# A change to a kernel

A Trainium2 kernel in raw Bass. Each change is traced through the code before it is run; then its result is given, and at the end why.

## The inputs

The reference program's inputs, by name, type and shape:

~~~text
x: float32 [16, 128, 128]
ctx_1024: float32 [16, 128, 128]
L0_xattn_Wq: float32 [128, 128]
L0_xattn_bq: float32 [128]
L0_xattn_Wk: float32 [128, 128]
L0_xattn_bk: float32 [128]
L0_xattn_Wv: float32 [128, 128]
L0_xattn_bv: float32 [128]
L0_xattn_Wo: float32 [128, 128]
L0_xattn_bo: float32 [128]
L0_ffn_Wqkv: float32 [6, 128, 3072]
L0_ffn_q_scale: float32 [6, 64]
L0_ffn_k_scale: float32 [6, 64]
L0_ffn_Wo: float32 [6, 1024, 128]
L0_ffn_ln_g: float32 [6, 128]
L0_ffn_ln_b: float32 [6, 128]
L0_ffn_W1: float32 [6, 128, 682]
L0_ffn_b1: float32 [6, 682]
L0_ffn_W2: float32 [6, 341, 128]
L0_ffn_b2: float32 [6, 128]
L1_xattn_Wq_c: float32 [128, 128]
L1_xattn_bq_c: float32 [128]
L1_xattn_Wk_s: float32 [128, 128]
L1_xattn_bk_s: float32 [128]
L1_xattn_Wv_s: float32 [128, 128]
L1_xattn_bv_s: float32 [128]
L1_xattn_Wq_s: float32 [128, 128]
L1_xattn_bq_s: float32 [128]
L1_xattn_Wk_c: float32 [128, 128]
L1_xattn_bk_c: float32 [128]
L1_xattn_Wv_c: float32 [128, 128]
L1_xattn_bv_c: float32 [128]
L1_xattn_Wg: float32 [128, 256]
L1_xattn_bg: float32 [128]
L1_ffn_wqkv: float32 [2, 128, 1536]
L1_ffn_q_scale: float32 [2, 64]
L1_ffn_k_scale: float32 [2, 64]
L1_ffn_wo: float32 [2, 512, 128]
L1_ffn_ln_g: float32 [2, 128]
L1_ffn_ln_b: float32 [2, 128]
L1_ffn_w1: float32 [2, 128, 682]
L1_ffn_b1: float32 [2, 682]
L1_ffn_w2: float32 [2, 341, 128]
L1_ffn_b2: float32 [2, 128]
~~~

## The kernel

This version passes the check below. Parts that the changes do not touch are left out, as marked.

~~~python
from contextlib import ExitStack
import numpy as np
import concourse.bass as bass
from concourse import mybir
ALU = mybir.AluOpType
ACT = mybir.ActivationFunctionType
F32 = mybir.dt.float32
I32 = mybir.dt.int32
BF16 = mybir.dt.bfloat16
AX = mybir.AxisListType
P = 128
NB = 16
# ... lines 13 to 16 left out
DH = 64
# ... lines 18 to 20 left out
EPS = 1e-5
QK_SCALE = 8.0
MAGIC = float(0x5F3759DF)
MASKED = -1e30
# ... lines 25 to 29 left out
def rotary_constants(window):
# ... lines 31 to 36 left out
    scale = base[None, :] ** power[:, None]
    two = lambda a: np.concatenate([a, a], -1)
    cos, sin, scale = two(np.cos(freqs)), np.sin(freqs), two(scale)
    sin = np.concatenate([-sin, sin], -1)
    return [a.astype(np.float32) for a in (QK_SCALE * cos * scale, QK_SCALE * sin * scale, cos / scale, sin / scale)]
# ... lines 42 to 50 left out
def build(nc, A, out):
# ... lines 52 to 59 left out
    with ExitStack() as ctx:
        sb = lambda name, shape, dt=F32: ctx.enter_context(nc.sbuf_tensor(name, shape, dt))
        sem = lambda name: ctx.enter_context(nc.semaphore(name))
        bank = [ctx.enter_context(nc.psum_tensor(f"bank{i}", [P, BLK], F32)) for i in range(8)]
# ... lines 64 to 87 left out
        yb = sb("yb", [P, 7])
# ... lines 89 to 91 left out
        arena = sb("arena", [P, 49 * BLK])
# ... lines 93 to 106 left out
        y_d, y_e, y_m = slot(32)[:, 0:256], slot(33)[:, 0:256], slot(34)[:, 0:256]
# ... lines 108 to 114 left out
        rs = [[slot(8 * i + 4 * c + 2) for c in range(2)] for i in range(2)]
        sq = [[slot(8 * i + 4 * c + 3) for c in range(2)] for i in range(2)]
        v_s = [slot(16 + i) for i in range(2)]
        q_t = [slot(18 + i) for i in range(2)]
        k_t = [slot(20 + i) for i in range(2)]
        pb = [[[slot(22 + 4 * i + 2 * g + j) for j in range(2)] for g in range(2)] for i in range(2)]
        pbt = [[slot(30 + 2 * i + g) for g in range(2)] for i in range(2)]
        vb = [slot(24 + 4 * i) for i in range(2)]
        o_t = [slot(34 + i) for i in range(2)]
        fcen, fsq, fxn = slot(36), slot(37), slot(38)
        ftok = quads(fcen)
        gl = [slot(39 + c) for c in range(3)]
        hid = [slot(42 + c) for c in range(3)]
        fx = sb("fx", [P, 4, P])
        fx_f = fx[:].rearrange("p b t -> p (b t)")
        ss = sb("ss", [P, 2, 2 * HU])
        ny = [sb(f"ny{i}", [P, 2, 2 * HU]) for i in range(2)]
        n_s, n_b, n_c = (sb(f"n_{n}", [P, 2, 2 * HU])[:] for n in "sbc")
        rnorm = [sb(f"rnorm{i}", [P, 2, 2 * HU]) for i in range(2)]
        amx = [sb(f"amx{i}", [P, 2, HU]) for i in range(2)]
        asum = [sb(f"asum{i}", [P, 2, HU]) for i in range(2)]
        ainv = [sb(f"ainv{i}", [P, 2, HU]) for i in range(2)]
        fy = [sb(f"fy{i}", [P, 4]) for i in range(3)]
        f_st = sb("f_st", [P, 4, 6])
        f_mv = sb("f_mv", [P, 4, 2])
        f_s, f_b, f_c = (sb(f"f_{n}", [P, 4])[:] for n in "sbc")
# ... lines 141 to 147 stand in the diff
        lt_y = [sb(f"lt_y{i}", [P, NB]) for i in range(2)]
        lt_a = sb("lt_a", [P, NB])
        lt_b = sb("lt_b", [P, NB])
        ld_c, ld_xw, ld_yw = sem("ld_c"), sem("ld_xw"), sem("ld_yw")
        ld_x = [sem(f"ld_x{k}") for k in range(NBLK)]
        ld_qkv, ld_rot, ld_wo, ld_ff = sem("ld_qkv"), sem("ld_rot"), sem("ld_wo"), sem("ld_ff")
        c_pool = sem("c_pool")
        io_ps, io_dve, in_act = sem("io_ps"), sem("io_dve"), sem("in_act")
        out_st = sem("out_st")
        LN = {n: sem("ln_" + n) for n in "mean cen sq var bc xn".split()}
        ln_rsqrt = sem("ln_rsqrt")
        FF = {n: sem("ff_" + n) for n in "x in tok st mv rstd bc xn aff up ge gelu hid y z outer".split()}
        XP = {n: sem("xp_" + n) for n in "p act dve".split()}
        V_READY, Q_READY, K_READY, BQ_READY, BO_READY, MASKS_READY = (1, 2, 5, 7), (3, 4, 6, 8), (2, 3, 4, 5), 1, 6, 13
        YP = {n: sem("yp_" + n) for n in "w we q1 q2 qk1 qk2 v ve s sm ex sc pt pte o oe di x1 g ge gt".split()}
        X0 = {n: sem("x0_" + n) for n in "km vm s mx0 mx1 mx2 mx3 ex0 ex1 ex2 ex3 pt0 pt1 pt2 pt3 pe0 pe1 pe2 pe3 vs n y res".split()}
        UNIT = "v ve aq ak mq mk qt kt qte kte o oe y res".split()
        BANK = "mx ex ri dv pt pte".split()
        AT = {n: [sem(f"at_{n}{i}") for i in range(2)] for n in UNIT}
        AT["hs"] = [[sem(f"at_hs{i}{j}") for j in range(2)] for i in range(2)]
        AT.update({n: sem("at_" + n) for n in "q k rq rk sqq sqk ssq ssk s".split()})
        AG = {n: [[sem(f"at_{n}{i}{g}") for g in range(2)] for i in range(2)] for n in BANK}
        vd = [sem(f"at_vd{i}") for i in range(2)]
        nt, rot_done = sem("nt"), sem("rot_done")
        PHASES = [dict(net=0, lo=0, hi=96, per_layer=16, layer0=0, depth=6, inner=1024, pre="L0_ffn_",
                       Wqkv="Wqkv", Wo="Wo", W1="W1", W2="W2"),
# ... lines 174 to 186 left out
        def at(eng, sem_, n):
            if n > 0:
                eng.wait_ge(sem_, n)
# ... lines 190 to 202 left out
        def inverse_root(k, s_, b_, c_, y0, y1, last):
            if k == 1:
                return nc.vector.tensor_scalar(y0.bitcast(I32), s_.bitcast(I32), -0.5, MAGIC, ALU.mult, ALU.add)
            if k in (2, 6):
                return nc.vector.tensor_tensor(b_, y0 if k == 2 else y1, s_, ALU.mult)
            if k == 3:
                return nc.vector.tensor_tensor(c_, b_, y0, ALU.mult)
            if k == 4:
                return nc.vector.scalar_tensor_tensor(out=b_, in0=c_, scalar=P1, in1=c_, op0=ALU.add, op1=ALU.mult)
            if k == 5:
                return nc.vector.scalar_tensor_tensor(out=y1, in0=b_, scalar=P0, in1=y0, op0=ALU.add, op1=ALU.mult)
            if k == 7:
                return nc.vector.scalar_tensor_tensor(out=c_, in0=b_, scalar=-0.5 * P2 ** 3, in1=y1, op0=ALU.mult, op1=ALU.mult)
            return nc.vector.scalar_tensor_tensor(out=last, in0=c_, scalar=1.5 * P2, in1=y1, op0=ALU.add, op1=ALU.mult)
# ... lines 217 to 239 left out
        def rsqrt(dve, i, before, var_sem, T, o, b0, b1_, at_):
            c = slice(b0, b1_)
            if i == 0:
                dve.wait_ge(var_sem, before + 1)
                var = bank[o][:, at_:at_ + 2 * (b1_ - b0)].rearrange("p (b a) -> p b a", a=2)[:, :, 0]
                nc.vector.tensor_scalar(lt_s[:, c], var, EPS, None, ALU.add).then_inc(T, 1)
                return
            dve.wait_ge(T, before * RSQ + i)
            ins = inverse_root(i, lt_s[:, c], lt_a[:, c], lt_b[:, c], lt_y[0][:, c], lt_y[1][:, c], rstd[:, c])
            ins.then_inc(T, 1)
        def dve_normalise(dve, m, k, o, dst):
            b = slice(k * BLK, (k + 1) * BLK)
            dve.wait_ge(LN["bc"], m * 4 + (k + 1))
            nc.vector.tensor_tensor(dst[:, b], cen[:, b], bank[o][:], ALU.mult).then_inc(LN["xn"], 1)
# ... lines 254 to 274 left out
        def g_normalise(dve, n, k, o):
            dve.wait_ge(LN["bc"], NBLK + n + 1)
            nc.vector.tensor_tensor(group(z, k), g_cen[n % 2], bank[o][:], ALU.mult).then_inc(LN["xn"], 1)
        batch = lambda a, b: a.rearrange("p (b t) -> p b t", b=NB)[:, b, :]
        def x_exponents(act, t, b):
            if t % 2 == 0:
                act.wait_ge(X0["mx%d" % t], b + 1)
                at(act, X0["pt%d" % t], b - 1)
                for r in range(4):
                    ins = nc.scalar.activation(x_p[t][b % 2][:, r, :], bank4[t][:, r, :], ACT.Exp,
                                               bias=x_mx[b % 2][:, 4 * t + r:4 * t + r + 1])
            else:
                act.wait_ge(X0["mx%d" % t], 2 * b + 2)
                ins = nc.scalar.activation(x_p[t][b % 2], x_p[t][b % 2], ACT.Exp)
            ins.then_inc(X0["ex%d" % t], 1)
# ... lines 290 to 305 left out
        def _(sp):
# ... lines 307 to 450 left out
            for i, n in enumerate(names):
                sp.dma_start(yw_in[:, i, :], A["L1_xattn_" + n]).then_inc(ld_yw, 16)
                sp.dma_start(yb[:, i:i + 1], col(A["L1_xattn_b" + n[1:]])).then_inc(ld_yw, 16)
            sp.dma_start(yw_in[:, 6:8, :], A["L1_xattn_Wg"].rearrange("o (a i) -> o a i", a=2)).then_inc(ld_yw, 16)
            sp.dma_start(yb[:, 6:7], col(A["L1_xattn_bg"])).then_inc(ld_yw, 16)
# ... lines 456 to 475 left out
        def _(pe):
# ... lines 477 to 577 left out
            def pe_phase(ph):
# ... lines 579 to 616 left out
                def scores_all(i, p):
                    if p == 0:
                        pe.wait_ge(YP["we"], 2)
# ... lines 620 to 712 left out
                def ff_gate(f, c, s):
# ... lines 714 to 717 left out
                    at(pe, FF["ge"], 3 * f + c)
                    nc.tensor.matmul(bank[2][0:w, :], w1[f // 4 % 2][:, HID + o:HID + o + w], fxn, start=True, stop=True
                                     ).then_inc(FF["up"], 1)
                def ff_up(f, c, s):
                    o, w = CH[c]
                    if c == 0:
                        pe.wait_ge(FF["ge"], 3 * f + 3)
# ... lines 725 to 740 left out
                        pe.wait_ge(LN["xn"], NBLK + n)
                        pe.wait_ge(X0["res"], 4 * n + 4)
                        g_mean(pe, n, n, 2)
                    if s % 2 == 1 and slot_ == 2:
                        g_var(pe, n, n, 2)
                    if s % 2 == 0 and slot_ == 0:
                        g_broadcast(pe, n, n, 2)
                def feed_forward_0(s, slot_):
                    if 1 <= s < 7:
                        group_norm(s, slot_)
                    c, f, before = ff_phase(ph, s)
                    if c == 0 and before >= 0 and slot_ == 1:
                        ff_down(before, s)
                    if c == 1 and f >= 0 and slot_ == 0:
                        ff_channels(f)
                    if 0 <= group_in(s) < 23 and slot_ == 3:
                        ff_tokens(group_in(s))
                    if c == 1 and f >= 0 and slot_ in (1, 2):
                        ff_gate(f, slot_ - 1, s)
                    if c == 2 and f >= 0 and slot_ == 0:
                        ff_gate(f, 2, s)
                    if c == 2 and f >= 0 and slot_ == 2:
                        ff_up(f, 0, s)
                    if c == 3 and f >= 0 and slot_ < 2:
                        ff_up(f, 1 + slot_, s)
                def group_norm_1(s, slot_):
# ... lines 767 to 773 stand in the diff
                    if slot_ == 3:
                        g_broadcast(pe, n, n - 8, 2)
                def feed_forward_1(s, slot_):
                    if s - lo in (1, 3):
                        group_norm_1(s, slot_)
                    c, f, before = ff_phase(ph, s)
                    if c == 0 and f >= 0 and slot_ == 0:
                        ff_mean(f, s)
                    if c == 0 and before >= 0 and slot_ == 1:
                        ff_down(before, s)
                    if c == 0 and f >= 0 and slot_ == 2:
                        ff_var(f)
                    if c == 0 and f >= 0 and slot_ == 3:
                        ff_broadcast(f, s)
                    if c == 0 and f >= 0 and slot_ == 4:
                        ff_gate(f, 0, s)
                    if c == 1 and f >= 0 and slot_ < 2:
                        ff_gate(f, 1 + slot_, s)
                    if c == 1 and f >= 0 and slot_ >= 2:
                        ff_up(f, slot_ - 2, s)
                def step_0(s):
                    if live(s):
                        if live(s - 1):
                            at(pe, AT["sqk"], un(1, s - 1))
                        else:
                            pe.wait_ge(X0["mx1"], 2 * NB)
# ... lines 800 to 808 left out
                    if live(s - 2):
                        if live(s - 3):
                            at(pe, AT["oe"][0], s - 2)
                        elif live(s - 4):
# ... lines 813 to 820 left out
                    if live(s - 1):
                        if live(s - 2):
                            at(pe, AT["qte"][1], s - 1)
                        elif live(s - 3):
# ... lines 825 to 857 left out
                    if live(s - 1):
                        if live(s - 3):
                            at(pe, AT["oe"][1], s - 2)
                        elif live(s - 2):
# ... lines 862 to 887 left out
                    if live(s - 2):
# ... lines 889 to 891 left out
                        elif live(s - 3):
# ... lines 893 to 898 left out
                def step_1(s):
# ... lines 900 to 903 left out
                    if live(s - 2):
                        if live(s - 3):
                            at(pe, AT["oe"][1], s - 2)
                        elif live(s - 4):
# ... lines 908 to 914 left out
                    if live(s - 1):
                        if live(s - 2):
                            at(pe, AG["pte"][0][0], nth(0, s - 2))
                        elif live(s - 3):
# ... lines 919 to 922 left out
                        elif live(s - 3):
# ... lines 924 to 1037 left out
            def y_gate(p):
                pe.wait_ge(YP["oe"], 2 * p + 2)
                at(pe, YP["ge"], p)
                if p == 0:
                    pe.wait_ge(LN["xn"], NBLK + 7)
                for a in range(2):
                    mm = nc.tensor.matmul(bank[6][:, 0:256], yw[:, 6 + a, :], y_o[p % 2][:, 256 * a:256 * a + 256], start=a == 0, stop=a == 1)
                mm.then_inc(YP["g"], 1)
# ... lines 1046 to 1095 left out
            def tail(project_out):
# ... lines 1097 to 1106 left out
                pe.wait_ge(FF["ge"], 3 * 30 + 1)
# ... lines 1108 to 1135 left out
            def between(s, part):
# ... lines 1137 to 1142 left out
                if (s, part) == (2, 1):
                    ff0(100, 0)
                    pe.wait_ge(FF["outer"], 3)
                    g_mean(pe, 6, 2, 6)
                if (s, part) == (2, 2):
                    g_var(pe, 6, 2, 6)
                    ff0(100, 1)
                if (s, part) == (3, 0):
                    g_broadcast(pe, 6, 2, 6)
                    ff0(100, 2)
                if (s, part) == (3, 1):
                    ff0(101, 0)
                if (s, part) == (4, 0):
                    ff0(101, 2)
                if s == 4 and part > 0:
                    ff0(102, part - 1)
                if (s, part) == (5, 0):
                    ff0(103, 1)
                if (s, part) == (5, 1):
                    pe.wait_ge(FF["outer"], 4)
                    g_mean(pe, 7, 3, 2)
                if (s, part) == (5, 2):
                    g_var(pe, 7, 3, 2)
                if (s, part) == (6, 1):
                    g_broadcast(pe, 7, 3, 2)
                if s in (7, 9):
# ... lines 1169 to 1175 stand in the diff
                    if part == 2:
                        g_broadcast(pe, n, n - 8, 2)
            def y_step(s):
                new, second, third, fourth = (y_pair(s - d) for d in range(4))
                between(s, 0)
                if new >= 0:
                    y_second_projections(new)
                if second >= 0:
                    y_scores(second)
                if fourth >= 0:
                    y_gate(fourth)
                between(s, 1)
                if third >= 0:
                    y_probs(third)
                if second >= 0:
                    y_values_in(second)
                if new >= 0:
                    y_first_projections(new)
                if third >= 0:
                    y_outputs(third)
                between(s, 2)
            turn_tokens(0)
            turn_tokens(1)
            pe.wait_ge(c_pool, 1)
            first_mean(0, 4)
            pe.wait_ge(ld_xw, 8 * 16)
# ... lines 1202 to 1260 left out
        def _(act):
# ... lines 1262 to 1268 left out
            def context(k):
                act.wait_ge(io_ps, 2 * k + 2)
                nc.scalar.activation(group(ctx_t, k), bank[1 + 2 * (k % 2)][:], ACT.Copy).then_inc(in_act, 1)
            def x_values_in(k, n, o):
                act.wait_ge(XP["p"], n)
                nc.scalar.activation(group(x_v, k), bank[o][:], ACT.Copy).then_inc(XP["act"], 1)
            def x_queries(k, n, o):
                act.wait_ge(XP["p"], n)
                act.wait_ge(XP["dve"], BQ_READY)
                nc.scalar.activation(group(x_q, k), bank[o][:], ACT.Identity, bias=xbq[:, 0:1], scale=float(1 / np.sqrt(XD))
                                     ).then_inc(XP["act"], 1)
            def masks():
                act.wait_ge(ld_c, 80)
                nc.scalar.activation(ident_b[:], ident[:], ACT.Copy).then_inc(XP["act"], 1)
                for n in range(2):
                    for a in range(2):
                        w = DH if n == 0 else P
                        o = 2 * DH * n + w * a
                        nc.scalar.activation(mask_b[n][:, a], mask_f[:, o:o + w].unsqueeze(1).to_broadcast([P, 4, w]), ACT.Copy
                                             ).then_inc(XP["act"], 1)
            def x_probs(t, b):
                act.wait_ge(X0["pt%d" % t], b + 1)
                at(act, X0["vs"], b)
                nc.scalar.activation(x_pt[t], bank4[4 + t % 2], ACT.Copy).then_inc(X0["pe%d" % t], 1)
# ... lines 1293 to 1305 left out
                    x_exponents(act, 1, s - 1)
                if live(s):
                    x_exponents(act, 3, s)
            context(0)
            act_square(act, 0, 0)
            x_values_in(0, 2, 6)
            context(1)
            act_square(act, 0, 1)
            context(2)
            x_values_in(1, 4, 6)
            context(3)
            x_queries(0, 5, 1)
            act_square(act, 0, 2)
            act_square(act, 0, 3)
            x_step(0)
            x_queries(1, 6, 7)
            x_values_in(2, 8, 5)
            x_queries(2, 9, 6)
            x_step(1)
            x_values_in(3, 11, 6)
            x_queries(3, 12, 7)
            masks()
            for s in range(2, NB + 2):
                x_step(s)
            def gate_weights():
                act.wait_ge(ld_yw, 14 * 16)
# ... lines 1332 to 1338 stand in the diff
                def square(i, p, c):
                    act.wait_ge(AT["rk" if c else "rq"], un(i, p))
                    at(act, AT["ssk" if c else "ssq"], un(i, p - 1))
                    nc.scalar.activation(sq[i][c], bank[c][:], ACT.Square).then_inc(AT["sqk" if c else "sqq"], 1)
                def turned(i, p, c):
                    act.wait_ge(AT["kt" if c else "qt"][i], p + 1)
                    at(act, AT["s"], un(i, p - 1))
                    nc.scalar.activation((k_t if c else q_t)[i], bank[5 + c][:], ACT.Copy
                                         ).then_inc(AT["kte" if c else "qte"][i], 1)
                def exponents(i, p, g):
                    act.wait_ge(AG["mx"][i][g], p + 1)
                    at(act, AG["pt"][i][g], nth(g, p - 2))
                    at(act, AG["ri"][i][g], nth(g, p - 2))
                    for j in range(4):
                        n = 4 * g + j
                        ins = nc.scalar.activation(pb[i][g][p % 2][:, j * P:(j + 1) * P], bank4[3 + g][:, j, :], ACT.Exp,
                                                   bias=amx[p % 2][:, i, n:n + 1],
                                                   accum_out=asum[p % 2][:, i, n:n + 1])
                    ins.then_inc(AG["ex"][i][g], 1)
                def exponents_all(i, p):
                    at(act, AG["pt"][i][0], p - 1)
                    at(act, AG["ri"][i][0], p - 1)
                    for g in range(2):
                        act.wait_ge(AG["mx"][i][g], p + 1)
                        for j in range(4):
                            h = 2 * j + g
                            ins = nc.scalar.activation(pb[i][0][p % 2][:, h * DH:(h + 1) * DH], bank[3 + g][:, j * DH:(j + 1) * DH],
                                                       ACT.Exp, bias=amx[p % 2][:, i, h:h + 1], accum_out=asum[p % 2][:, i, h:h + 1])
                        ins.then_inc(AG["ex"][i][g], 1)
                def probs_all(i, p):
                    act.wait_ge(AG["pt"][i][0], p + 1)
                    at(act, AT["o"][i], p)
                    nc.scalar.activation(pbt[i][0], bank[5 + i][:], ACT.Copy).then_inc(AG["pte"][i][0], 1)
                def probs(i, p, g):
                    act.wait_ge(AG["pt"][i][g], nth(g, p))
                    at(act, AT["o"][i], p)
                    nc.scalar.activation(pbt[i][g], bank[5 + g][:], ACT.Copy).then_inc(AG["pte"][i][g], 1)
                def values(i, p):
                    act.wait_ge(AT["v"][i], p + 1)
                    at(act, AT["o"][i], p)
                    nc.scalar.activation(v_s[i], bank[7][:], ACT.Copy).then_inc(AT["ve"][i], 1)
                def outputs(i, p):
# ... lines 1381 to 1385 left out
                    if ni == 0:
                        for half in range(2):
                            ins = nc.scalar.activation(o_t[i][:, 256 * half:256 * half + 256], bank[7 - half][:, 0:256], ACT.Copy)
                        ins.then_inc(AT["oe"][i], 1)
                    else:
                        nc.scalar.activation(o_t[i], bank[7][:], ACT.Copy).then_inc(AT["oe"][i], 1)
                def ff_tokens(f):
                    act.wait_ge(FF["in"], f + 1)
                    at(act, FF["bc"], f)
                    nc.scalar.activation(fcen, bank[2][:], ACT.Copy).then_inc(FF["tok"], 1)
# ... lines 1396 to 1399 left out
                def ff_affine(f):
# ... lines 1401 to 1407 left out
                    nc.scalar.activation(fxn, bank[2][:] if ni == 0 else fxn, ACT.Identity, scale=lnp[w][:, 0:1], bias=lnp[w][:, 1:2]
                                         ).then_inc(FF["aff"], 1)
                def ff_gelu(f):
                    for c in range(3):
                        w = CH[c][1]
                        act.wait_ge(FF["ge"], 3 * f + c + 1)
                        nc.scalar.activation(gl[c][0:w, :], gl[c][0:w, :], ACT.Gelu, bias=b1[f // 4 % 2][0:w, 3 + c:4 + c]
# ... lines 1415 to 1501 left out
                    if live(s - 2):
                        outputs(0, s - 2)
                return (step_0, ff_tokens, ff_affine, ff_gelu) if ni == 0 else (step_1, outputs)
            def y_project(p, a):
                act.wait_ge(YP["q1"], p + 1)
                at(act, YP["s"], p)
                nc.scalar.activation(y_qk[0][:, 2 * a:2 * a + 2, :], bank4[0][:, 2 * a:2 * a + 2, :], ACT.Identity, bias=yb[:, a:a + 1]
                                     ).then_inc(YP["qk1"], 1)
            def y_values_in(p):
                act.wait_ge(YP["v"], p + 1)
                at(act, YP["o"], p)
                nc.scalar.activation(y_v, bank4[7], ACT.Copy).then_inc(YP["ve"], 1)
            def y_exponents(p):
                act.wait_ge(YP["sm"], 4 * p + 2)
                nc.scalar.activation(y_p[p % 2], y_p[p % 2], ACT.Exp, scale=float(1 / np.sqrt(P))).then_inc(YP["ex"], 1)
            def y_probs(p):
                act.wait_ge(YP["pt"], p + 1)
                at(act, YP["o"], p)
                nc.scalar.activation(y_pt, bank4[4], ACT.Copy).then_inc(YP["pte"], 1)
            def y_outputs(p, a):
                act.wait_ge(YP["o"], p + 1)
                at(act, YP["g"], p - 1)
                at(act, YP["x1"], p - 1)
                at(act, YP["di"], p - 1)
                nc.scalar.activation(y_o[p % 2][:, 256 * a:256 * a + 256], bank[5][:, 256 * a:256 * a + 256], ACT.Identity,
                                     bias=yb[:, 4 + a:5 + a]).then_inc(YP["oe"], 1)
# ... lines 1528 to 1535 stand in the diff
            def half_output(h, o):
                act.wait_ge(io_ps, 3 * NBLK + h)
                nc.scalar.activation(half(o_st[3], h), bank[o][:, 0:256], ACT.Copy).then_inc(in_act, 1)
            def half_square(h):
                act.wait_ge(FF["tok"], 32 + h)
                nc.scalar.activation(half(fsq, h), half(fcen, h), ACT.Square).then_inc(FF["st"], 1)
            def half_affine(h):
                act.wait_ge(FF["xn"], 56 + h)
                nc.scalar.activation(half(fxn, h), half(fxn, h), ACT.Identity, scale=lnp[1][:, 0:1], bias=lnp[1][:, 1:2]
                                     ).then_inc(FF["aff"], 1)
            def half_gelu(h, c, o):
                w = CH[c][1]
                act.wait_ge(FF["up"], 6 * (31 + h) + c + 1)
                act.wait_ge(FF["hid"], 3 * 30 + c + 1)
                nc.scalar.activation(half(gl[c], h)[0:w, :], bank[o][0:w, 0:256], ACT.Gelu, bias=b1[1][0:w, 3 + c:4 + c]
                                     ).then_inc(FF["gelu"], 1)
            def full_gelu(c, o):
                w = CH[c][1]
                if c == 0:
                    act.wait_ge(FF["ge"], 3 * 30 + 1)
                else:
                    act.wait_ge(FF["up"], 6 * 30 + c + 1)
                nc.scalar.activation(gl[c][0:w, :], gl[c][0:w, :] if c == 0 else bank[o][0:w, :], ACT.Gelu, bias=b1[1][0:w, 3 + c:4 + c]
                                     ).then_inc(FF["gelu"], 1)
            def tail(outputs):
                outputs(1, 111)
# ... lines 1562 to 1590 left out
            def y_step(s):
                new, second, third, fourth = (y_pair(s - d) for d in range(4))
# ... lines 1593 to 1595 left out
                if fourth >= 0:
                    y_gate(fourth)
# ... lines 1598 to 1624 left out
        def _(pool):
# ... lines 1626 to 1631 left out
            def rotary_scales(layer):
# ... lines 1633 to 1637 left out
                for c in range(2):
                    nc.gpsimd.tensor_tensor(rot[w][:, 2 * c, :], rot_c[0 if layer < 6 else 1][:, 2 * c, :], qks[:, c, :], ALU.mult)
                    for a in range(2):
                        ins = nc.gpsimd.tensor_tensor(rot[w][:, 2 * c + 1, a * hd:(a + 1) * hd],
                                                      rot_c[0 if layer < 6 else 1][:, 2 * c + 1, a * hd:(a + 1) * hd],
                                                      qks[:, c, (1 - a) * hd:(2 - a) * hd], ALU.mult)
                ins.then_inc(rot_done, 1)
            for s in range(NB + 1):
                if s >= 1:
# ... lines 1647 to 1649 left out
                    nc.gpsimd.tensor_tensor(x_vm[b % 2], batch(x_v, b).unsqueeze(1).to_broadcast([P, 4, P]), v_mask[:], ALU.mult
                                            ).then_inc(X0["vm"], 1)
                if s < NB:
                    at(pool, X0["s"], 2 * s - 2)
                    pool.wait_ge(XP["dve"], K_READY[s // 4])
                    nc.gpsimd.tensor_tensor(x_km[s % 2], batch(x_k, s).unsqueeze(1).to_broadcast([P, 4, P]),
                                            head_m[:].unsqueeze(2).to_broadcast([P, 4, P]), ALU.mult).then_inc(X0["km"], 1)
                if s == 4:
                    rotary_scales(0)
            def pool_phase(ph):
                lo, hi, ni = ph["lo"], ph["hi"], ph["net"]
                live = lambda p: lo <= p < hi
                def add(i, p, c):
                    pool.wait_ge(AT["rk" if c else "rq"], un(i, p))
                    t = rc[i][c][p % 2]
                    nc.gpsimd.tensor_tensor(t, t, rs[i][c], ALU.add).then_inc(AT["ak" if c else "aq"][i], 1)
                def normal(i, p, c):
# ... lines 1667 to 1669 left out
                    nc.gpsimd.tensor_tensor(t, t, rnorm[p % 2][:, i, HU * c:HU * c + HU].unsqueeze(2).to_broadcast([P, HU, DH]),
                                            ALU.mult).then_inc(AT["mk" if c else "mq"][i], 1)
                def divide_all(i, p):
                    pool.wait_ge(AG["ri"][i][0], p + 1)
                    t = heads(pb[i][0][p % 2])
                    nc.gpsimd.tensor_tensor(t, t, ainv[p % 2][:, i, :].unsqueeze(2).to_broadcast([P, HU, DH]), ALU.mult
                                            ).then_inc(AG["dv"][i][0], 1)
                def ff_normalise(f):
# ... lines 1678 to 1681 left out
                    nc.gpsimd.tensor_tensor(ftok, ftok, fy[2][:].unsqueeze(2).to_broadcast([P, 4, P]), ALU.mult
                                            ).then_inc(FF["xn"], 1)
                def divide(i, p, g):
                    pool.wait_ge(AG["ri"][i][g], nth(g, p))
                    t = quads(pb[i][g][p % 2])
                    nc.gpsimd.tensor_tensor(t, t, ainv[p % 2][:, i, 4 * g:4 * g + 4].unsqueeze(2).to_broadcast([P, 4, P]),
                                            ALU.mult).then_inc(AG["dv"][i][g], 1)
                def step_0(s):
                    if live(s - 1):
                        add(1, s - 1, 0)
# ... lines 1692 to 1699 left out
                    if live(s):
                        add(0, s, 0)
                    if live(s - 2):
                        divide_all(0, s - 2)
                    if live(s):
                        add(0, s, 1)
                        add(1, s, 1)
                    if live(s - 2):
                        divide_all(1, s - 2)
                def step_1(s):
                    if live(s - 2):
                        divide(0, s - 2, 1)
                    if live(s - 1):
                        normal(0, s - 1, 0)
                        normal(0, s - 1, 1)
                    if live(s):
                        add(0, s, 1)
                    if live(s - 2):
                        divide(1, s - 2, 0)
                    if live(s - 1):
                        normal(1, s - 1, 1)
                    if live(s - 2):
                        divide(1, s - 2, 1)
                    if live(s - 1):
                        add(1, s - 1, 0)
                        normal(1, s - 1, 0)
                        divide(0, s - 1, 0)
                    if live(s):
                        add(1, s, 1)
                        add(0, s, 0)
                return (step_0, ff_normalise) if ni == 0 else (step_1, divide)
# ... lines 1731 to 1737 stand in the diff
                pool.wait_ge(YP["oe"], 2 * p + 1)
                x = base_x[:, 256 * p:256 * p + 256]
                nc.gpsimd.tensor_tensor(x, x, y_o[p % 2][:, 256:512], ALU.add).then_inc(YP["x1"], 1)
            def y_scale(p):
                pool.wait_ge(YP["sm"], 4 * p + 4)
                nc.gpsimd.tensor_tensor(y_p[p % 2], y_p[p % 2], y_inv[:].unsqueeze(2).to_broadcast([P, 4, P]), ALU.mult
                                        ).then_inc(YP["sc"], 1)
            def y_step(s):
                second, fourth = y_pair(s - 1), y_pair(s - 3)
                if fourth >= 0:
                    y_difference(fourth)
                    y_add(fourth)
                if second >= 0:
                    y_scale(second)
            for s in range(98):
                t0(s)
                if s % 16 == 12 and s // 16 < 6:
                    rotary_scales(s // 16 + 1)
            rotary_scales(7)
            for s in range(10):
                if s == 2:
                    ff0_normalise(23)
                y_step(s)
            t1(96)
            y_step(10)
            y_step(11)
# ... lines 1764 to 1766 left out
        def _(dve):
# ... lines 1768 to 1770 left out
            def x_keys(k, n, o):
                dve.wait_ge(XP["p"], n)
                nc.vector.tensor_scalar(group(x_k, k), bank[o][:], xb[:, 1:2], None, ALU.add).then_inc(XP["dve"], 1)
# ... lines 1774 to 1780 left out
            def x_sums(b):
                dve.wait_ge(X0["vs"], b + 1)
                at(dve, X0["n"], 2 * b)
                nc.vector.reciprocal(x_rec, bank4[6][:, 1, :]).then_inc(X0["n"], 1)
            def x_outputs(b):
                dve.wait_ge(X0["n"], 2 * b + 1)
                at(dve, X0["y"], b + 1)
                nc.vector.tensor_tensor(x_o, bank4[6][:, 0, :], x_rec, ALU.mult).then_inc(X0["n"], 1)
            def x_residual(b):
# ... lines 1790 to 1793 left out
                nc.vector.scalar_tensor_tensor(out=x, in0=bank4[7][:, 0, :], scalar=xbo[:, 0:1], in1=x,
                                               op0=ALU.add, op1=ALU.add).then_inc(X0["res"], 1)
# ... lines 1796 to 1823 left out
            def outer(ph, k):
                dve.wait_ge(FF["z"], 4 * (ph["layer0"] + ph["depth"] - 1) + k + 1)
                nc.vector.tensor_tensor(group(base_x, k), group(base_x, k), group(z, k), ALU.add).then_inc(FF["outer"], 1)
            def dve_phase(ph):
                lo, hi, ni = ph["lo"], ph["hi"], ph["net"]
                live = lambda p: lo <= p < hi
                def rotate(i, p, c):
# ... lines 1831 to 1837 left out
                    nc.vector.tensor_tensor(heads(rc[i][c][p % 2]), src,
                                            r[:, 2 * c, :].unsqueeze(1).to_broadcast([P, HU, DH]), ALU.mult)
                    hd = DH // 2
                    for a in range(2):
                        dst = heads(rs[i][c])[:, :, a * hd:(a + 1) * hd]
                        ins = nc.vector.tensor_tensor(dst, src[:, :, (1 - a) * hd:(2 - a) * hd],
                                                      r[:, 2 * c + 1, a * hd:(a + 1) * hd].unsqueeze(1).to_broadcast([P, HU, hd]),
                                                      ALU.mult)
                    ins.then_inc(AT["rk" if c else "rq"], 1)
# ... lines 1847 to 1854 left out
                def outputs(p):
                    dve.wait_ge(AT["o"][1], p + 1)
                    at(dve, AT["y"][0], p)
                    for part in range(2):
                        ins = nc.vector.tensor_copy(o_t[1][:, 256 * part:256 * part + 256], bank[7 - part][:, 0:256])
                    ins.then_inc(AT["oe"][1], 1)
                def sum_squares(i, p, c):
                    dve.wait_ge(AT["sqk" if c else "sqq"], un(i, p))
                    nc.vector.tensor_reduce(ss[:, i, HU * c:HU * c + HU], heads(sq[i][c]), AX.X, ALU.add
                                            ).then_inc(AT["ssk" if c else "ssq"], 1)
                def newton(p, first, last):
                    for k in range(first, last):
                        if k == 0:
                            dve.wait_ge(AT["ssq"], un(1, p))
                            dve.wait_ge(AT["ssk"], un(1, p))
                            ins = nc.vector.tensor_scalar(n_s, ss[:], 1e-24, None, ALU.max)
                        else:
# ... lines 1872 to 1876 left out
                            ins = inverse_root(k, n_s, n_b, n_c, ny[0][:], ny[1][:], rnorm[p % 2][:])
                        ins.then_inc(nt, 1)
# ... lines 1879 to 1889 left out
                def row_sum_all(i, p):
# ... lines 1891 to 1893 left out
                    nc.vector.reciprocal(ainv[p % 2][:, i, :], asum[p % 2][:, i, :]).then_inc(AG["ri"][i][0], 1)
                def row_sum(i, p, g):
# ... lines 1896 to 1898 left out
                    nc.vector.reciprocal(ainv[p % 2][:, i, n], asum[p % 2][:, i, n]).then_inc(AG["ri"][i][g], 1)
                def residual(i, p):
                    x = zb[:, batch_of(ph, p, i), :]
                    dve.wait_ge(AT["y"][i], nth(i, p))
                    nc.vector.tensor_tensor(x, bank4[7][:, 0, :], x, ALU.add).then_inc(AT["res"][i], 1)
                def ff_stats(f):
                    dve.wait_ge(FF["tok"], f + 1)
                    for j in range(4):
                        ins = nc.vector.bn_stats(f_st[:, j, :], ftok[:, j, :])
                    ins.then_inc(FF["st"], 1)
                def ff_aggregate(f):
                    dve.wait_ge(FF["st"], f + 1)
                    for j in range(4):
                        ins = nc.vector.bn_aggr(f_mv[:, j, :], f_st[:, j, :])
                    ins.then_inc(FF["mv"], 1)
# ... lines 1914 to 1916 left out
                def ff_newton(f):
                    for k in range(NSQ):
                        if k == 0:
                            dve.wait_ge(FF["mv"], f + 1)
                            var = f_mv[:, :, 1] if ni == 0 else bank[2][:, 0:8].rearrange("p (b a) -> p b a", a=2)[:, :, 0]
                            ins = nc.vector.tensor_scalar(f_s, var, EPS, None, ALU.add)
                        else:
                            dve.wait_ge(FF["rstd"], NSQ * f + k)
                            ins = inverse_root(k, f_s, f_b, f_c, fy[0][:], fy[1][:], fy[2][:])
                        ins.then_inc(FF["rstd"], 1)
                def ff_normalise(f):
                    dve.wait_ge(FF["bc"], f + 1)
                    nc.vector.tensor_tensor(fxn, fcen, bank[2][:], ALU.mult).then_inc(FF["xn"], 1)
                def ff_gate(f, c):
                    w = CH[c][1]
                    dve.wait_ge(FF["up"], 6 * f + c + 1)
                    nc.vector.tensor_copy(gl[c][0:w, :], bank[2][0:w, :]).then_inc(FF["ge"], 1)
                def ff_hidden(f, c):
# ... lines 1935 to 1937 left out
                    nc.vector.scalar_tensor_tensor(out=hid[c][0:w, :], in0=bank[2][0:w, :], scalar=b1[f // 4 % 2][0:w, c:c + 1],
                                                   in1=gl[c][0:w, :], op0=ALU.add, op1=ALU.mult).then_inc(FF["hid"], 1)
                def ff_close(f):
                    b = slice((f % 4) * BLK, (f % 4 + 1) * BLK)
                    dve.wait_ge(FF["y"], f + 1)
                    nc.vector.scalar_tensor_tensor(out=z[:, b], in0=bank[2][:], scalar=lnp[f // 4 % 2][:, 2:3], in1=z[:, b],
                                                   op0=ALU.add, op1=ALU.add).then_inc(FF["z"], 1)
# ... lines 1945 to 2087 left out
                    feed_forward_1(s, 4)
                    if live(s):
                        sum_squares(1, s, 1)
                        newton(s, 0, 3)
                        newton(s, 3, 6)
                return (step_0, feed_forward_0) if ni == 0 else (step_1, residual)
            def y_project(p, a):
                dve.wait_ge(YP["q2"], p + 1)
                at(dve, YP["s"], p)
                nc.vector.tensor_scalar(y_qk[1][:, 2 * a:2 * a + 2, :], bank4[1][:, 2 * a:2 * a + 2, :], yb[:, 2 + a:3 + a], None, ALU.add
                                        ).then_inc(YP["qk2"], 1)
            def y_row_max(p):
                dve.wait_ge(YP["s"], p + 1)
                at(dve, YP["sm"], 4 * p - 2)
                nc.vector.tensor_reduce(y_mx[:], bank4[3], AX.X, ALU.max).then_inc(YP["sm"], 1)
            def y_subtract(p):
                dve.wait_ge(YP["sm"], 4 * p + 1)
                at(dve, YP["pt"], p - 1)
                nc.vector.tensor_tensor(y_p[p % 2], bank4[3], y_mx[:].unsqueeze(2).to_broadcast([P, 4, P]), ALU.subtract
                                        ).then_inc(YP["sm"], 1)
            def y_row_sum(p):
                dve.wait_ge(YP["ex"], p + 1)
                at(dve, YP["sm"], 4 * p)
                nc.vector.tensor_reduce(y_sum[:], y_p[p % 2], AX.X, ALU.add).then_inc(YP["sm"], 1)
            def y_inverse(p):
                dve.wait_ge(YP["sm"], 4 * p + 3)
# ... lines 2114 to 2132 stand in the diff
            dve_centre(dve, 0, 0, 4, base_x)
            dve.wait_ge(ld_xw, 8 * 16)
            nc.vector.tensor_scalar(xbq[:], xb[:, 0:1], float(1 / np.sqrt(XD)), None, ALU.mult).then_inc(XP["dve"], 1)
            x_keys(0, 1, 5)
            dve_centre(dve, 0, 1, 7, base_x)
            first_newton(0, 1, 4)
            tokens(2)
            x_keys(1, 3, 5)
            tokens(3)
            dve_normalise(dve, 0, 0, 4, z)
            dve_centre(dve, 0, 2, 0, base_x)
            dve_centre(dve, 0, 3, 2, base_x)
            first_newton(1, 4, 7)
            x_step(0)
            for k in range(1, NBLK):
                dve_normalise(dve, 0, k, 3 + k, z)
            x_keys(2, 7, 4)
            x_step(1)
            x_keys(3, 10, 7)
            dve.wait_ge(X0["y"], 1)
            nc.vector.tensor_tensor(xbo[:], bank[7][:, 256:257], xb[:, 2:3], ALU.add).then_inc(XP["dve"], 1)
            for s in range(2, NB + 1):
                x_step(s)
            t0, ff0 = dve_phase(PHASES[0])
            t1, residual = dve_phase(PHASES[1])
            def half_centre(h, o):
                dve.wait_ge(FF["in"], 32 + h)
                nc.vector.tensor_tensor(half(fcen, h), half(fx_f, h), bank[o][:, 0:256], ALU.subtract).then_inc(FF["tok"], 1)
            def half_newton(h, o):
                c = slice(2 * h, 2 * h + 2)
                for k in range(NSQ):
                    if k == 0:
                        dve.wait_ge(FF["mv"], 32 + h)
                        var = bank[o][:, 0:4].rearrange("p (b a) -> p b a", a=2)[:, :, 0]
                        ins = nc.vector.tensor_scalar(f_s[:, c], var, EPS, None, ALU.add)
                    else:
                        dve.wait_ge(FF["rstd"], NSQ * (31 + h) + k)
                        ins = inverse_root(k, f_s[:, c], f_b[:, c], f_c[:, c], fy[0][:, c], fy[1][:, c], fy[2][:, c])
                    ins.then_inc(FF["rstd"], 1)
            def half_normalise(h, o):
                dve.wait_ge(FF["bc"], 32 + h)
                dve.wait_ge(FF["up"], 6 * 31)
                nc.vector.tensor_tensor(half(fxn, h), half(fcen, h), bank[o][:, 0:256], ALU.mult).then_inc(FF["xn"], 1)
            def half_hidden(h, c, o):
# ... lines 2177 to 2180 left out
                nc.vector.scalar_tensor_tensor(out=half(hid[c], h)[0:w, :], in0=bank[o][0:w, 0:256], scalar=b1[1][0:w, c:c + 1],
                                               in1=half(gl[c], h)[0:w, :], op0=ALU.add, op1=ALU.mult).then_inc(FF["hid"], 1)
            def full_hidden(c, o):
# ... lines 2184 to 2186 left out
                nc.vector.scalar_tensor_tensor(out=hid[c][0:w, :], in0=bank[o][0:w, :], scalar=b1[1][0:w, c:c + 1],
                                               in1=gl[c][0:w, :], op0=ALU.add, op1=ALU.mult).then_inc(FF["hid"], 1)
            def full_close(o):
                dve.wait_ge(FF["y"], 31)
                x = group(z, 2)
                nc.vector.scalar_tensor_tensor(out=x, in0=bank[o][:], scalar=lnp[1][:, 2:3], in1=x, op0=ALU.add, op1=ALU.add
                                               ).then_inc(FF["z"], 1)
            def half_close(h, o):
                dve.wait_ge(FF["y"], 32 + h)
                x = half(group(z, 3), h)
                nc.vector.scalar_tensor_tensor(out=x, in0=bank[o][:, 0:256], scalar=lnp[1][:, 2:3], in1=x, op0=ALU.add, op1=ALU.add
                                               ).then_inc(FF["z"], 1)
            def half_outer(h):
                dve.wait_ge(FF["z"], 32 + h)
                x = half(group(base_x, 3), h)
                nc.vector.tensor_tensor(x, x, half(group(z, 3), h), ALU.add).then_inc(FF["outer"], 1)
# ... lines 2203 to 2242 left out
                    ff0(101, 2)
                if s == 4 and part > 0:
                    ff0(102, part - 1)
                if (s, part) == (5, 0):
                    ff0(103, 1)
                    outer(PHASES[0], 3)
                if (s, part) == (5, 1):
                    g_centre(dve, 7, 3, 2)
                if (s, part) == (5, 2):
                    g_newton(dve, 7, 3, 2)
                if (s, part) == (6, 1):
                    g_normalise(dve, 7, 3, 2)
                if s in (7, 9):
                    n = 8 + (s - 7) // 2
                    if part == 0:
                        g_centre(dve, n, n - 8, 2)
                    if part == 1:
                        g_newton(dve, n, n - 8, 2)
                    if part == 2:
                        g_normalise(dve, n, n - 8, 2)
            def y_step(s):
                new, second, third, fourth = (y_pair(s - d) for d in range(4))
                between(s, 0)
                if second >= 0:
                    y_row_max(second)
                if new >= 0:
# ... lines 2269 to 2289 stand in the diff
            y_step(0)
            t0(98)
            for s in range(1, 10):
                y_step(s)
            t1(96)
            y_step(10)
            y_step(11)
            for s in range(97, 112 + 2):
                t1(s)
                if s in (111, 113):
                    outer(PHASES[1], (s - 111) // 2)
            tail(residual)
_INS = ["x", "ctx_1024"] + ["L0_xattn_" + n for n in "Wq bq Wk bk Wv bv Wo bo".split()] \
    + ["L0_ffn_" + n for n in "Wqkv q_scale k_scale Wo ln_g ln_b W1 b1 W2 b2".split()] \
    + ["L1_xattn_" + n for n in "Wq_c bq_c Wk_s bk_s Wv_s bv_s Wq_s bq_s Wk_c bk_c Wv_c bv_c Wg bg".split()] \
    + ["L1_ffn_" + n for n in "wqkv q_scale k_scale wo ln_g ln_b w1 b1 w2 b2".split()]
def kernel(**inputs):
    import concourse.bacc as _bacc
    from concourse.bass_utils import run_bass_kernel_spmd as _run
    nc = _bacc.Bacc("TRN2", target_bir_lowering=False, num_devices=1)
    arrays, aps = {}, {}
    for name in _INS:
        a = np.ascontiguousarray(inputs[name])
        arrays[f"in_{name}_dram"] = a
        aps[name] = nc.dram_tensor(f"in_{name}_dram", a.shape, mybir.dt.from_np(a.dtype), kind="ExternalInput").ap()
    out = nc.dram_tensor("out_0_dram", (NB, P, P), F32, kind="ExternalOutput").ap()
# ... lines 2316 to 2318 left out
~~~

## The check

Each version is built for the chip and then run in the instruction-level simulator with its race detector on. The run must end, and the outputs must be finite and agree with the reference within bounds. A version can fail by a data race, a semaphore race, a deadlock, NaN or inf, wrong values, a read of memory that it has not written, or a refusal by the build. The simulator fills memory that was never written with NaN and refuses most reads of bytes that still belong to an earlier tile. The race detector takes semaphore waits and drains, with what follows from them, as order. Queue order serves between TensorE's matmuls and transposes, except in the row-tile case below; on another engine it does not order a compute instruction's write after an earlier compute instruction's read, whatever the distance. It also counts as data races, when nothing orders them, two engines on one PSUM bank and 32-partition quadrant, reads included; two matmuls from different row tiles of one tiling mode into one bank and quadrant; and two Pool instructions in which different Q7 cores both read or both write the same 16 partitions, the cores being counted from each operand's start partition. A wait on an engine's compute instruction covers its earlier compute instructions. Most reads of SBUF or PSUM bytes last written under another tensor's name are refused, padding included.

## Change 1, to the kernel above

~~~diff
--- before.py
+++ after.py
@@ -141,7 +141,7 @@
         y_mx = sb("y_mx", [P, 4])
         y_sum = sb("y_sum", [P, 4])
         y_inv = sb("y_inv", [P, 4])
-        y_nb = sb("y_nb", [P, 1])
+        y_hb = sb("y_hb", [P, 1])
         xbq = sb("xbq", [P, 1])
         rstd = sb("rstd", [P, NB])
         lt_s = sb("lt_s", [P, NB])
@@ -767,7 +767,7 @@
                     n = 10 + (s - lo - 1) // 2
                     if slot_ == 0:
                         pe.wait_ge(LN["xn"], NBLK + n)
-                        pe.wait_ge(YP["gt"], 8 * (n - 7))
+                        pe.wait_ge(YP["gt"], 4 * (n - 7))
                         g_mean(pe, n, n - 8, 2)
                     if slot_ == 2:
                         g_var(pe, n, n - 8, 2)
@@ -1169,7 +1169,7 @@
                     n = 8 + (s - 7) // 2
                     if part == 0:
                         pe.wait_ge(LN["xn"], NBLK + n)
-                        pe.wait_ge(YP["gt"], 8 * (n - 7))
+                        pe.wait_ge(YP["gt"], 4 * (n - 7))
                         g_mean(pe, n, n - 8, 2)
                     if part == 1:
                         g_var(pe, n, n - 8, 2)
@@ -1332,7 +1332,7 @@
                 for g in range(2):
                     act.wait_ge(YP["w"], g + 1)
                     nc.scalar.activation(yw[:, 4 * g:4 * g + 4, :], bank4[3 + g], ACT.Copy).then_inc(YP["we"], 1)
-                nc.scalar.activation(y_nb[:], yb[:, 6:7], ACT.Copy, scale=-1.0).then_inc(YP["we"], 1)
+                nc.scalar.activation(y_hb[:], yb[:, 6:7], ACT.Copy, scale=0.5).then_inc(YP["we"], 1)
             def act_phase(ph):
                 lo, hi, ni = ph["lo"], ph["hi"], ph["net"]
                 live = lambda p: lo <= p < hi
@@ -1528,8 +1528,8 @@
             def y_gate(p):
                 act.wait_ge(YP["g"], p + 1)
                 act.wait_ge(YP["we"], 3)
-                at(act, YP["gt"], 4 * p - 1)
-                nc.scalar.activation(y_e, bank[6][:, 0:256], ACT.Exp, scale=-1.0, bias=y_nb[:, 0:1]).then_inc(YP["ge"], 1)
+                at(act, YP["gt"], 2 * p - 1)
+                nc.scalar.activation(y_e, bank[6][:, 0:256], ACT.Tanh, scale=0.5, bias=y_hb[:, 0:1]).then_inc(YP["ge"], 1)
             def output(k, o):
                 act.wait_ge(io_ps, 2 * NBLK + k + 1)
                 nc.scalar.activation(o_st[k], bank[o][:], ACT.Copy).then_inc(in_act, 1)
@@ -1731,7 +1731,7 @@
             (t0, ff0_normalise), (t1, _) = pool_phase(PHASES[0]), pool_phase(PHASES[1])
             def y_difference(p):
                 pool.wait_ge(YP["oe"], 2 * p + 2)
-                at(pool, YP["gt"], 4 * p - 1)
+                at(pool, YP["gt"], 2 * p - 1)
                 o = y_o[p % 2]
                 nc.gpsimd.tensor_tensor(y_d, o[:, 0:256], o[:, 256:512], ALU.subtract).then_inc(YP["di"], 1)
             def y_add(p):
@@ -2114,19 +2114,16 @@
                 at(dve, YP["sc"], p)
                 nc.vector.reciprocal(y_inv[:], y_sum[:]).then_inc(YP["sm"], 1)
             def y_gate(p, part):
-                dve.wait_ge(YP["ge"], p + 1)
-                at(dve, YP["gt"], 4 * p + part)
                 x = base_x[:, 256 * p:256 * p + 256]
                 if part == 0:
-                    ins = nc.vector.tensor_scalar(y_e, y_e, 1e30, 1.0, ALU.min, ALU.add)
-                elif part == 1:
-                    ins = nc.vector.reciprocal(y_e, y_e)
-                elif part == 2:
+                    dve.wait_ge(YP["ge"], p + 1)
                     dve.wait_ge(YP["di"], p + 1)
-                    ins = nc.vector.tensor_tensor(y_m, y_e, y_d, ALU.mult)
+                    at(dve, YP["gt"], 2 * p)
+                    ins = nc.vector.scalar_tensor_tensor(out=y_m, in0=y_e, scalar=1.0, in1=y_d, op0=ALU.add, op1=ALU.mult)
                 else:
+                    dve.wait_ge(YP["gt"], 2 * p + 1)
                     dve.wait_ge(YP["x1"], p + 1)
-                    ins = nc.vector.tensor_tensor(x, x, y_m, ALU.add)
+                    ins = nc.vector.scalar_tensor_tensor(out=x, in0=y_m, scalar=0.5, in1=x, op0=ALU.mult, op1=ALU.add)
                 ins.then_inc(YP["gt"], 1)
             tokens(0)
             tokens(1)
@@ -2269,21 +2266,17 @@
                     y_project(new, 0)
                 if second >= 0:
                     y_subtract(second)
-                if fourth >= 0:
-                    y_gate(fourth, 0)
                 between(s, 1)
                 if new >= 0:
                     y_project(new, 1)
-                if fourth >= 0:
-                    y_gate(fourth, 1)
                 if second >= 0:
                     y_row_sum(second)
                 if fourth >= 0:
-                    y_gate(fourth, 2)
+                    y_gate(fourth, 0)
                 if second >= 0:
                     y_inverse(second)
                 if fourth >= 0:
-                    y_gate(fourth, 3)
+                    y_gate(fourth, 1)
                 between(s, 2)
             for s in range(98):
                 t0(s)
~~~

### Trace

1. Hunks in order.
- 141: `y_nb` renamed `y_hb`, SBUF `[P, 1]`, same size.
- 767: PE `group_norm_1` wait on `YP["gt"]` goes from `8*(n-7)` to `4*(n-7)`, n = 10, 11.
- 1169: PE `between` wait, same change, n = 8, 9.
- 1332: ACT writes `y_hb = 0.5*yb[:, 6:7]` in place of `-1.0*`; still the third increment of `YP["we"]`.
- 1528: ACT `y_gate` writes `y_e` from `bank[6][:, 0:256]` with Tanh, scale 0.5, bias `y_hb`; wait on `gt` goes from `4p-1` to `2p-1`.
- 1731: Pool `y_difference` (writes `y_d`) wait on `gt` goes from `4p-1` to `2p-1`.
- 2114: DVE `y_gate` drops from four parts to two `scalar_tensor_tensor`; touches `y_e`, `y_d`, `y_m`, `base_x`, semaphores `ge`, `di`, `x1`, `gt`.
- 2269: DVE `y_step` calls parts 0 and 1 where parts 2 and 3 stood.

2. Counting `YP["gt"]`. The printed increment is `ins.then_inc(YP["gt"], 1)` in DVE `y_gate`. Before: four per pair p; part 2 finished at 4p+3, part 3 at 4p+4. After: part 0 finishes at 2p+1, part 1 at 2p+2. `base_x[:, 256*p:256*p+256]` with 2048 columns (NB × P) gives p = 0..7; the old largest wait, 8·(11−7) = 32, equals 4·8 and agrees. The new final count is 16.

3. Is any other wait on `gt` left on the old scale? The printed ones are the two PE waits, ACT `y_gate`, Pool `y_difference` and DVE `y_gate`; all are in the diff. Parts left out are marked as untouched and their waits are not visible. PE `y_gate` waits on `oe`, `ge`, `xn`; ACT `y_outputs` on `o`, `g`, `x1`, `di`. Their increments per pair are unchanged.

4. PE waits. `g_mean(pe, n, n-8, 2)` works on group n−8; `bank` is `[P, BLK]` fp32, so a group is 512 columns, pairs 2k and 2k+1. n = 8: wait 4, which is 2·1+2, part 1 of pair 1 done. n = 9: 8, pair 3. n = 10: 12, pair 5. n = 11: 16, pair 7, the last increment. Each wait marks the same event as before (old 8, 16, 24, 32) and is reached. Part 1 keeps the place of old part 3 in the DVE stream, so no cycle is added.

5. ACT write of `y_e` against the previous pair's read. The only reader of `y_e` now is part 0, `in0=y_e`. ACT p = 0: `at` gets −1, no wait. p = 1: `gt >= 1`, part 0 of pair 0 done. p = 4: 7 = 2·3+1, part 0 of pair 3. p = 7: 13 = 2·6+1, part 0 of pair 6. The overwrite always follows the read. Against ACT's own earlier write of `y_e`: part 0 of p−1 waited `ge >= p`, so that order follows through the same wait. DVE no longer writes `y_e`.

6. Pool write of `y_d`. Its reader is part 0, `in1=y_d`. `at(pool, YP["gt"], 2*p-1)` gives no wait, 1, 7, 13 for p = 0, 1, 4, 7, the same values as step 5, each the completion of part 0 of p−1. The old `4p-1` = 4(p−1)+3 named the matching old part 2.

7. DVE part 0. It reads `y_e` after `ge >= p+1` and `y_d` after `di >= p+1`. It writes `y_m`, which part 1 of p−1 read on the same engine; queue order does not cover that, so a wait is needed. `at(dve, YP["gt"], 2*p)`: p = 0 none, p = 1 waits 2, p = 4 waits 8, p = 7 waits 14; 2(p−1)+2 = 2p is exactly part 1 of p−1. That line closes it.

8. DVE part 1. It reads `y_m`, written by part 0 with only `y_inverse` between. The Trainium skill, "VectorE: DVE Perf Modes", warns that the pipeline flush does not make a same-engine read after write safe. `dve.wait_ge(YP["gt"], 2*p+1)` waits for part 0 itself: 1, 3, 9, 15. `x` is read and written after Pool's `y_add`, held by `x1 >= p+1`. The dropped `ge` wait is implied, since part 0 waited on it.

9. Waits removed with old parts 0 and 1. They were `ge >= p+1` and `gt >= 4p`, `4p+1`. The first was met earlier in the DVE stream, before `between(s, 1)`, `y_project(new, 1)` and `y_row_sum(second)`. Did one of these lean on it? `ge` marks ACT's read of `bank[6]` and write of `y_e`. `y_project` reads `bank4[1]` and writes `y_qk[1]` under `q2` and `s`. `y_row_sum` reads `y_p`, writes `y_sum` under `ex` and `sm`. Neither touches bank 6 or `y_e`. The printed `between` calls at part 1 use bank 2 (`g_centre(dve, 7, 3, 2)`, `g_newton(..., 2)`). PE uses bank 6 in `between` only at s = 2 and (3, 0): `g_mean(pe, 6, 2, 6)` through `g_broadcast(pe, 6, 2, 6)`. The first gate matmul into bank 6 holds `pe.wait_ge(LN["xn"], NBLK + 7)`, the seventh `g_normalise` (n = 6), which ends DVE's use of that bank in those `between` steps; later ones hold `ge >= p`. The DVE lines for those steps and `y_pair` are left out.

10. Did old `gt >= 4p` order something else? It covered part 3 of p−1 and every earlier DVE instruction. `y_row_sum` writes `y_sum`, read by the previous `y_inverse`; its own `at(dve, YP["sm"], 4*p)` is that instruction's increment. `y_project` has `at(dve, YP["s"], p)` for the PE readers. Both stand on their own waits.

11. Deadlock. ACT gate p needs part 0 of p−1, issued in an earlier DVE step, at the place of old part 2. DVE's `ge` wait moved later in its stream, which only relaxes it. Every threshold is at most 16. Only DVE increments `gt`, in one chain, so each value has one meaning.

12. `y_hb`. Written under that name in `gate_weights` after `ld_yw >= 14*16`, which includes the load of `yb[:, 6:7]` (6·2+2 = 14 DMAs). Read in `y_gate` after `we >= 3`; the increments are 1, 2 for `yw` and 3 for `y_hb`. The printed uses of `y_nb` are all renamed.

13. Values. With g the bank value and b the bias: old `y_e` = 1/(1+exp(−(g+b))) = sigmoid(g+b), x += sigmoid·d. New `y_e` = tanh(0.5g + 0.5b), since an activation computes func(scale·in + bias). `y_m` = (`y_e`+1)·d; x = 0.5·`y_m` + x. 0.5(1+tanh(u/2)) = sigmoid(u), so the results agree. Tanh is bounded, so the removed `1e30` clamp has no job left. The operand order `(in0 op0 scalar) op1 in1` matches `inverse_root` k = 4 and k = 7.

14. Legality. The Trainium skill, "ScalarE: Activation LUTs", lists Tanh among the functions, in the same set as exp, with a 4 ULP budget. PSUM input with an SBUF pointer bias keeps its form. Both new DVE instructions take fp32 SBUF tensors starting at partition 0 (`arena` slots 32 to 34, `base_x`), shape 128×256, with immediate scalars, the same operand pairs the removed `tensor_tensor` calls had. No space is added.

15. Weighing. Every printed wait on `gt` maps onto the same event as before, the removed waits are replaced or implied, and the arithmetic is an identity. The riskiest new access is part 0's write of `y_m` over part 1's earlier read, closed by `at(dve, YP["gt"], 2 * p)`; next is ACT's overwrite of `y_e`, closed by `2 * p - 1`. The remaining risk is an unprinted wait on `gt` or an unprinted reliance on the early `ge` wait. The forecast is a pass.

Verdict before the run: it passes the check (chance of passing: 88 in 100).

### Result

The version passed the check. It also gave the right result on a Trainium2 chip.

## Why change 1 passed

A near version failed with a data race:

~~~text
RaceCondition: Single-core race (core 0)
WRITE(arena) without proper synchronization with prior op READ(arena) which is DVE instruction #4130, but this WRITE is only synchronized with DVE instructions through #4129.
Prior Instruction I-48808 : DVE TensorScalarPtr wait:S[yp_x1]>=7 out=[dt.float32@base_x_set+1536:[[2048, 128], [1, 256]]] in=[dt.float32@arena_set+17408:[[25088, 128], [1, 256]], 0.5, dt.float32@base_x_set+1536:[[2048, 128], [1, 256]]] op0=AluOpType.mult reverse0=False op1=AluOpType.add reverse1=False apply_transpose=False is_tensor_scalar_addr=False is_scalar_tensor_tensor=True is_tensor_tensor_scan=False negate_second_output=False  update:S[yp_gt]++1
[cut]
~~~

From that version to this one:

~~~diff
--- before.py
+++ after.py
@@ -2119,4 +2119,5 @@
                     dve.wait_ge(YP["ge"], p + 1)
                     dve.wait_ge(YP["di"], p + 1)
+                    at(dve, YP["gt"], 2 * p)
                     ins = nc.vector.scalar_tensor_tensor(out=y_m, in0=y_e, scalar=1.0, in1=y_d, op0=ALU.add, op1=ALU.mult)
                 else:
~~~

DVE `y_gate` now increments `YP["gt"]` twice per pair: part 0 brings it to 2p+1, part 1 to 2p+2. The weakest place is `y_m`: part 0 of pair p overwrites it, and part 1 of pair p−1 read it on the same engine. The check's rule is that outside TensorE, queue order does not order a compute instruction's write after an earlier compute instruction's read. `at(dve, YP["gt"], 2 * p)` supplies the wait.

The near version lacked that line. Its prior instruction I-48808 is part 1: scalar 0.5, `base_x_set+1536` = 256·6, so pair 6, `yp_x1>=7`, reading `arena_set+17408` = 34·512, which is `slot(34)`, `y_m`. The writing instruction is cut; it is likely part 0 of pair 7. Its other waits, `ge` and `di`, lead through ACT's and Pool's `2 * p - 1` = 13 only to part 0 of pair 6. With the line, it waits for 14, the increment of I-48808's counterpart. The old kernel had `at(dve, YP["gt"], 4 * p + part)` there.

The Trainium skill, "VectorE: DVE Perf Modes", measures stale data for a same-engine read after a write; it does not say whether this write after a read harms on the chip, and no chip run of the near version is shown.

The trace in hindsight. Step 7 decided it, naming the line the near version lacked; its values 2, 8, 14 recount correctly.

Step 3 rested on left-out lines holding no old-scale wait on `gt`; step 9 on left-out DVE `between` lines and `y_pair`, and on a guessed order of `LN["xn"]` increments; step 4 took `BLK` as 512, which offset 17408 = 34·512 supports. The pass settles both doubts of step 15 for the simulator, and the chip run confirms the values of step 13.

To carry over. When a chain of VectorE steps in raw Bass is merged and its semaphore recounted, check that the first step, where it overwrites a scratch buffer the previous trip's last step read, still comes after a wait that covers that step (on its increment or on that of a later VectorE compute instruction, directly or through other engines) or after an explicit drain; waits routed through other engines may reach only the step before.
